# A change to a kernel

A Trainium2 kernel in raw Bass. Each change is traced through the code before it is run; then its result is given, and at the end why.

## The inputs

From the reference program:

~~~python
kernel_name = 'mk_vit_tower_cls_d1_tok_img1024_r4_720e75'
~~~

The reference program's inputs, by name, type and shape:

~~~text
x: float32 [32, 3, 96, 96]
cls_tok: float32 [1, 1, 256]
L0_tok_W: float32 [256, 768]
L0_tok_b: float32 [256]
L0_tok_pos_embd: float32 [1, 36, 256]
L0_attn_Wq: float32 [256, 256]
L0_attn_Wk: float32 [256, 256]
L0_attn_Wv: float32 [256, 256]
L0_attn_Wo: float32 [256, 256]
L0_attn_Wg1: float32 [256, 16]
L0_attn_Wg2: float32 [16, 256]
L0_attn_ln_w: float32 [256]
L0_attn_ln_b: float32 [256]
L0_ffn_gate_weight: float32 [32, 256]
L0_ffn_gate_bias: float32 [32]
L0_ffn_w_gate: float32 [32, 256, 128]
L0_ffn_w_up: float32 [32, 256, 128]
L0_ffn_w_down: float32 [32, 128, 256]
L0_ffn_shared_w_gate: float32 [256, 128]
L0_ffn_shared_w_up: float32 [256, 128]
L0_ffn_shared_w_down: float32 [128, 256]
L0_ffn_anchor_w_gate: float32 [16, 256, 64]
L0_ffn_anchor_w_up: float32 [16, 256, 64]
L0_ffn_anchor_w_down: float32 [16, 64, 256]
~~~

## The kernel

This version passes the check below. Parts that the changes do not touch are left out, as marked.

~~~python
from contextlib import ExitStack
import numpy as np
import concourse.bass as bass
from concourse import mybir
F32 = mybir.dt.float32
I32 = mybir.dt.int32
U32 = mybir.dt.uint32
ALU = mybir.AluOpType
ACT = mybir.ActivationFunctionType
AX = mybir.AxisListType
P = 128
D = 256
KC = D // P
IMAGES, PATCHES = 32, 36
SEQ = PATCHES + 1
TOKENS = IMAGES * SEQ
PC = 3 * 16 * 16 // P
HEADS, HD = 16, 16
TT = 3 * SEQ
TP = 112
TILES = [TT] * (IMAGES // 3) + [IMAGES % 3 * SEQ]
NT = len(TILES)
BLOCKS = [[0, 1], [2, 3], [4, 5], [6, 7], [8, 9], [10]]
# ... lines 24 to 26 left out
FIRST = [tiles[0] * TT for tiles in BLOCKS]
# ... lines 28 to 30 left out
EXPERTS, GROUPS, TOPK = 32, 4, 6
GE = EXPERTS // GROUPS
ANCHORS = 16
LISTS = EXPERTS + ANCHORS
CHOICES = TOPK + 1
RANKED = EXPERTS + 2
TAKEN = 2.0 ** 100
ROUTED_SCALE, ANCHOR_ALPHA = 0.2, 0.1
HIDDEN, ANCHOR_HIDDEN = P, P // 2
UP_COLS, ANCHOR_UP_COLS = KC * 2 * HIDDEN, KC * 2 * ANCHOR_HIDDEN
WX, ANCHOR_WX = UP_COLS + D, ANCHOR_UP_COLS + D
ANCHOR_COLS = ANCHORS * ANCHOR_WX
# ... lines 43 to 58 stand in the diff
def build(nc, pt, wt, posr, brow, wqkv, wo, wg1, wg2, lnwb, gwt, gbias, sgu, sd, wx,
          ident_c, cmask_c, turn_c, parity_c, cs_c, before_c, small_c, out):
    with ExitStack() as ctx:
        def sb(name, shape, dt=F32):
            return ctx.enter_context(nc.sbuf_tensor(name, shape, dt))
        def sem(name):
            return ctx.enter_context(nc.semaphore(name))
        W = sb("W", [P, W_COLS])
# ... lines 67 to 105 left out
        bias_rt = sb("bias_rt", [P, EXPERTS])
        w_sgu = sb("w_sgu", [P, KC, D])
        w_sd = sb("w_sd", [P, D])
        ident = sb("ident", [P, P])
        causal = sb("causal", [TT, TT])
        turn = sb("turn", [P, P])
        parity = sb("parity", [P, 2])
# ... lines 113 to 125 stand in the diff
        e_sb = sb("e_sb", [P, 2 * HEADS * TT])
        energy = e_sb[:, :].rearrange("p (u h t) -> p u h t", u=2, h=HEADS)
        stats = sb("stats", [P, 2, 6])
        mv = sb("mv", [P, 3, 2, 2])
        nwt = sb("nwt", [P, 4, 3, 2])
        nwt_i = nwt[:, :, :, :].bitcast(I32)
        sig = sb("sig", [P, 2, EXPERTS])
# ... lines 133 to 143 left out
        base = sb("base", [P, LISTS])
        warm = sb("warm", [P, 1])
        least = sb("least", [P, 2 * GROUPS])
        fifth = sb("fifth", [P, 2])
        magic = sb("magic", [P, 3, 2])
        rnk = sb("rnk", [P, 2, LISTS])
# ... lines 150 to 164 stand in the diff
            at[0] += n
            assert at[0] <= 2 * HEADS * TT
            return v
        G = later(4 * ROW).rearrange("p (u r) -> p u r", u=4)
        GT = later(2 * D).rearrange("p (u k s) -> p u k s", u=2, k=KC)
        S = later(2 * P).rearrange("p (u s) -> p u s", u=2)
# ... lines 171 to 184 stand in the diff
        emb_ps, h_emb, ln_ok, xn_ok, xnT_ps, xnT_ok = (sem("emb_ps"), sem("h_emb"), sem("ln_ok"), sem("xn_ok"),
                                                        sem("xnT_ps"), sem("xnT_ok"))
        qk_ps, qk_ok, v_ps, v_ok, wg_ps, wg_ok = (sem("qk_ps"), sem("qk_ok"), sem("v_ps"), sem("v_ok"), sem("wg_ps"),
                                                  sem("wg_ok"))
        gate_ps, gate_ok, rot_ps, rope_ok, qh_ok = sem("gate_ps"), sem("gate_ok"), sem("rot_ps"), sem("rope_ok"), sem("qh_ok")
        en_ps, en_ok, av_ps, og_ok, sq_ok = sem("en_ps"), sem("en_ok"), sem("av_ps"), sem("og_ok"), sem("sq_ok")
        wo_ps, h2_ok, x2_ok, x2T_ps, x2T_ok = (sem("wo_ps"), sem("h2_ok"), sem("x2_ok"), sem("x2T_ps"), sem("x2T_ok"))
        rt_ps, rt_ok, ch_ok, ch_done, rank_ps, slot_ok = (sem("rt_ps"), sem("rt_ok"), sem("ch_ok"), sem("ch_done"),
                                                          sem("rank_ps"), sem("slot_ok"))
        su_ps, ss_ok, sh_ok, sd_ps, hs_ok = sem("su_ps"), sem("ss_ok"), sem("sh_ok"), sem("sd_ps"), sem("hs_ok")
        wide_ok, fold_ps, bias_ok, fold_ok = sem("wide_ok"), sem("fold_ps"), sem("bias_ok"), sem("fold_ok")
        dchain = sem("dchain")
        ini, ini_d = sem("ini"), sem("ini_d")
        scat, scat_anchor, empty = sem("scat"), sem("scat_anchor"), sem("empty")
        cols_ok, table_ps, table_ok = sem("cols_ok"), sem("table_ps"), sem("table_ok")
        g_ld = [sem(f"g_ld{u}") for u in range(4)]
# ... lines 201 to 227 stand in the diff
        def patch_view(b):
            lo = PC * FIRST[b]
            return patches[:, lo:lo + PC * SIZES[b]].rearrange("p (c t) -> p c t", c=PC)
        def load_chunk(eng, c):
            n = SIZES[0]
            eng.dma_start(w_patch[:, c, :], wt[:, c, :]).then_inc(chunk[c], 16)
            eng.dma_start(patches[:, c * n:(c + 1) * n], pt[:, c * n:(c + 1) * n]).then_inc(chunk[c], 16)
# ... lines 235 to 243 left out
        def _(sp):
            for c in range(0, PC, 2):
                load_chunk(sp, c)
            for dst, src in ((posb, posr), (brow_sb, brow)):
                sp.dma_start(dst[:, :], src).then_inc(ld["first"], 16)
            for dst, src in ((w_g1, wg1), (w_g2, wg2)):
                sp.dma_start(dst[:, :], src).then_inc(ld["gates"], 16)
            for dst, src in ((ident, ident_c), (small, small_c)):
                sp.dma_start(dst[:, :], src).then_inc(ld["consts"], 16)
            def load_patches(b):
                lo = PC * FIRST[b]
                sp.dma_start(patches[:, lo:lo + PC * SIZES[b]], pt[:, lo:lo + PC * SIZES[b]]).then_inc(ld[f"patch{b}"], 16)
            load_patches(1)
            sp.dma_start(w_qkv[:, :, :], wqkv).then_inc(ld["consts"], 16)
            for dst, src in ((turn, turn_c), (parity, parity_c)):
                sp.dma_start(dst[:, :], src).then_inc(ld["consts"], 16)
            sp.dma_start(cossin[:, :, :], cs_c).then_inc(ld["consts"], 16)
            for dst, src in ((w_o, wo), (ln_wb, lnwb), (w_route, gwt), (w_sgu, sgu)):
                sp.dma_start(dst[:, :, :], src).then_inc(ld["rest"], 16)
            for dst, src in ((causal, cmask_c), (before, before_c), (bias_rt, gbias), (w_sd, sd)):
                sp.dma_start(dst[:, :], src).then_inc(ld["rest"], 16)
            for b in range(2, NB):
                load_patches(b)
# ... lines 267 to 276 stand in the diff
            sp.wait_ge(h2_ok, NT)
            for p in range(LATE_PIECES):
                width = -(-(late[2] - late[1]) // LATE_PIECES)
                lo = late[1] + p * width
                hi = min(lo + width, late[2])
                sp.dma_start(W[:, lo:hi], wx[:, lo:hi]).then_inc(ld["late1"], 16)
# ... lines 283 to 290 stand in the diff
                    sp.wait_ge(meta_ok, i - 3)
                else:
                    sp.wait_ge(av_ps, NT)
                row = entry(mybir.EngineType.SP, 1, i, DUMMY_ROW)
# ... lines 295 to 305 stand in the diff
                sp.dma_start(out_v[:, lo:hi, :], h[0:TP, lo:hi, :]).then_inc(out_st, 16)
            sp.wait_ge(out_st, 16 * len(PIECES[-1]))
# ... lines 308 to 321 stand in the diff
                    pool.indirect_dma_start(rows_d, bass.IndirectOffsetOnAxis(ap=slot[0:n, t, j:j + 1], axis=0),
                                            xrow[0:n, t, :], None).then_inc(done, 16)
            half = CHOICES // 2 + 1
            for b, tiles in enumerate(BLOCKS[:-1]):
                pool.wait_ge(slot_ok, b + 1)
                for t in tiles:
                    scatter(t, [0], scat_anchor)
                for t in tiles:
                    scatter(t, range(1, half if t == NT - 2 else CHOICES), scat)
            pool.wait_ge(slot_ok, NB)
# ... lines 332 to 344 stand in the diff
                t, at = BLOCKS[b][i], i * TT
                if b and lo == 0:
                    pe.wait_ge(ld[f"patch{b}"], 16)
                if i == 0 and b and lo == 0:
# ... lines 349 to 358 left out
            def fold():
                pe.wait_ge(ld["rest"], 16 * 8)
                pe.wait_ge(ini, 5)
# ... lines 362 to 368 left out
            def normed_transposes(b):
# ... lines 370 to 372 left out
                for t in BLOCKS[b]:
                    i, at = within(b, t)
# ... lines 375 to 378 left out
            def project_heads(b):
                n = SIZES[b]
                pe.wait_ge(xnT_ok, b + 1)
                for half in range(2):
                    for c in range(KC):
                        lo = half * D + c * P
# ... lines 385 to 388 left out
            def project_values(b):
                for t in BLOCKS[b]:
                    i, at = within(b, t)
# ... lines 392 to 495 left out
            def shared_up(b):
# ... lines 497 to 501 left out
                elif b < 4:
                    pe.wait_ge(en_ok, 4 * NT)
# ... lines 504 to 510 left out
            def shared_down(b):
# ... lines 512 to 516 left out
                for t in BLOCKS[b]:
                    (i, at), n = within(b, t), TILES[t]
                    m = pe.matmul(down_bank(b)[0:n, i * D:(i + 1) * D], s_hid[:, b % 2, at:at + n], w_sd[:, :],
                                  start=True, stop=True)
# ... lines 521 to 529 stand in the diff
                if j == -1:
                    embed(0, 0)
                    embed(0, 1)
                    gate_weights()
# ... lines 534 to 604 left out
            pe.wait_ge(table_ok, 1)
            pe.wait_ge(hs_ok, NB)
            def turn_rows(i, u):
                pe.wait_ge(g_ld[u % 4], (i - u % 4) * 4 + 16)
# ... lines 609 to 643 stand in the diff
                load_chunk(act, c)
            def widen():
                act.wait_ge(ld["rest"], 16 * 8)
                act.wait_ge(ini, 5)
                for k in range(KC):
                    act.activation(w_ow[:, k, :], w_o[:, k, :], ACT.Copy, scale=ln_wb[:, k, 0:1])
# ... lines 650 to 652 left out
            def fold_bias():
                act.wait_ge(fold_ps, 1)
                act.copy(bias_o[:, :], B[3][:, 0:D]).then_inc(bias_ok, 1)
            def normal(dst, src, t, b, w, done):
                n, i = TILES[t], t - BLOCKS[b][0]
                act.activation(dst, src, ACT.Identity, scale=nwt[0:n, 1, w, i:i + 1], bias=nwt[0:n, 3, w, i:i + 1]).then_inc(done, 1)
# ... lines 659 to 664 left out
            def normed_copy(b):
                act.wait_ge(xnT_ps, b + 1)
                act.copy(xnT[:, :, 0:SIZES[b]], two_chunks(B[1], SIZES[b])).then_inc(xnT_ok, 1)
            def qkv_copies(b):
# ... lines 669 to 673 left out
                for t in BLOCKS[b]:
# ... lines 675 to 677 left out
                    act.copy(v_pad[0:n, i, :, 2 * HD:3 * HD], of_pair[:, :, 1, :]).then_inc(v_ok, 1)
            def gate_tanh(b):
                act.wait_ge(gate_ps, b + 1)
                act.activation(gate_th[:, :, 0:SIZES[b]], two_chunks(B[2], SIZES[b]), ACT.Tanh, scale=0.5).then_inc(gate_ok, 1)
            def split_heads(b):
                act.wait_ge(rope_ok, b + 1)
                for odd in range(2):
                    m = act.activation(q_two[:, odd, :, 0:SIZES[b]], qk[:, 0:KC, 0:SIZES[b]], ACT.Copy,
                                       scale=parity[:, odd:odd + 1])
# ... lines 687 to 694 left out
            def second_copy(b):
                act.wait_ge(x2T_ps, b + 1)
                act.copy(x2T[:, :, FIRST[b]:FIRST[b] + SIZES[b]], two_chunks(B[1], SIZES[b])).then_inc(x2T_ok, 1)
# ... lines 698 to 708 left out
            act.wait_ge(ini, 1)
            act.activation(warm[:, :], ones[:, 0:1], ACT.Silu)
            act.wait_ge(wg_ps, 1)
            act.copy(w_gate[:, :, :].rearrange("p k d -> p (k d)"), B[2][:, 0:KC * D]).then_inc(wg_ok, 1)
            for j in range(0, NB + 1):
                _, ahead, mid, last = stage(j)
# ... lines 715 to 745 left out
            def list_weights(i, anchor):
                size = ANCHOR_WX if anchor else WX
                top = (ANCHOR_COLS if anchor else W_COLS) - size
                return W[:, bass.ds(entry(mybir.EngineType.Activation, 0, i, top), size)]
# ... lines 750 to 782 stand in the diff
            def mark(ins):
                count[0] += 1
                ins.then_inc(dchain, 1)
                return count[0]
            def until(n):
                dve.wait_ge(dchain, n)
            def step(ins):
                until(mark(ins))
# ... lines 791 to 817 left out
            def norms(ahead):
                if ahead is not None:
                    dve.wait_ge(xn_ok, BLOCKS[ahead][-1] + 1)
# ... lines 821 to 823 left out
                dve.scalar_tensor_tensor(nwt[:, 3, 1:3, :], mv[:, 1:3, :, 0], -1.0, nwt[:, 1, 1:3, :],
                                         ALU.mult, ALU.mult).then_inc(ln_ok, 1)
            def choose_eight(b):
# ... lines 827 to 831 left out
                ahead, tie = cmp[0:n, 0, 0:k], cmp[0:n, 1, 0:k]
                dve.wait_ge(rt_ok, b + 1)
                step(dve.tensor_tensor(sct, s, bias_rt[0:n, :].unsqueeze(1).to_broadcast([n, k, EXPERTS]), ALU.add))
                for g in range(GROUPS * k):
                    lo = g % GROUPS * GE
# ... lines 837 to 859 left out
            def take_experts(b):
                k, n = len(BLOCKS[b]), TT
                dve.scalar_tensor_tensor(chosen[0:n, 0:k, 0:EXPERTS], swept[0:n, 0:k, 0:EXPERTS], TAKEN,
                                         ones[0:n, 0:k * EXPERTS].rearrange("p (k e) -> p k e", k=k), ALU.is_equal, ALU.mult)
                return mark(dve.tensor_tensor(ai[0:n, 0:k], ti[0:n, 0:k, 2], unit[0:n, 0:k], ALU.logical_shift_right))
            def anchor_number(b):
                k, n = len(BLOCKS[b]), TT
                return mark(dve.tensor_copy(group_of[0:n, 0:k], ai[0:n, 0:k]))
# ... lines 868 to 874 stand in the diff
                dve.wait_ge(ch_ok, b + 1)
                return mark(dve.tensor_tensor(xrow[0:n, t0:t0 + k, D:D + EXPERTS], chosen[0:n, 0:k, 0:EXPERTS],
                                              sig[0:n, 0:k, :], ALU.mult))
            def weight_sums(b):
                t0, k, n = BLOCKS[b][0], len(BLOCKS[b]), TT
                return mark(dve.reduce_sum(wsum[0:n, 0, 0:k], xrow[0:n, t0:t0 + k, D:D + EXPERTS], axis=AX.X))
# ... lines 881 to 886 left out
            def weights(b):
                t0, k, n = BLOCKS[b][0], len(BLOCKS[b]), TT
                w = xrow[0:n, t0:t0 + k, D:D + EXPERTS]
                dve.tensor_tensor(w, w, wsum[0:n, 1, 0:k].unsqueeze(2).to_broadcast([n, k, EXPERTS]),
                                  ALU.mult).then_inc(ch_done, 1)
# ... lines 892 to 946 left out
            def place(b):
# ... lines 948 to 957 left out
                dve.scalar_tensor_tensor(slot[0:TT, t0:t0 + k, :], top_slots[0:TT, 0:k, :], -1.0,
                                         ones[0:TT, 0:8 * k].rearrange("p (k e) -> p k e", k=k),
                                         ALU.add, ALU.mult).then_inc(slot_ok, 1)
                dve.wait_ge(slot_ok, b + 1)
            def embedded(b):
                dve.wait_ge(emb_ps, b + 1)
                t0, k, n = BLOCKS[b][0], len(BLOCKS[b]), TILES[BLOCKS[b][0]]
                dve.tensor_tensor(h[0:n, t0:t0 + k, :], B[0][0:n, 0:k * D].rearrange("p (k d) -> p k d", k=k),
                                  posb[0:n, :].unsqueeze(1).to_broadcast([n, k, D]), ALU.add).then_inc(h_emb, 1)
# ... lines 967 to 975 left out
            def rope(b):
# ... lines 977 to 988 left out
                dve.tensor_tensor(qk[:, :, 0:n], qk[:, :, 0:n], rp[:, :, 0:n], ALU.add).then_inc(rope_ok, 1)
                dve.wait_ge(rope_ok, b + 1)
            def mask_energy(b, t):
                i, n = t - BLOCKS[b][0], TILES[t]
                for r in range(STRIPS):
                    dve.wait_ge(en_ps, 4 * t + r + 1)
                    dve.tensor_tensor(energy[0:n, i, 4 * r:4 * r + 4, 0:n],
                                      B[4 + r][0:n, 0:4 * n].rearrange("p (h t) -> p h t", h=4),
                                      causal[0:n, 0:n].unsqueeze(1).to_broadcast([n, 4, n]),
                                      ALU.mult).then_inc(en_ok, 1)
            def apply_gate(b):
# ... lines 1000 to 1002 left out
                dve.scalar_tensor_tensor(og[:, :, 0:n], gate_th[:, :, 0:n], 1.0,
                                         B[2][:, 0:KC * BT].rearrange("p (c t) -> p c t", c=KC)[:, :, 0:n],
                                         ALU.add, ALU.mult).then_inc(og_ok, 1)
# ... lines 1006 to 1018 left out
            def add_attention(b):
                for t in BLOCKS[b]:
                    i, n = t - BLOCKS[b][0], TILES[t]
                    dve.scalar_tensor_tensor(h[0:n, t, :], B[3 + 4 * i][0:n, 0:D], nwt[0:n, 1, 0, i:i + 1], h[0:n, t, :],
                                             ALU.mult, ALU.add).then_inc(h2_ok, 1)
# ... lines 1024 to 1031 left out
            def shared_mult(b):
# ... lines 1033 to 1036 left out
                dve.tensor_tensor(s_hid[:, b % 2, 0:n], s_gate[:, b % 2, 0:n], up_bank(b)[:, BT:BT + n],
                                  ALU.mult).then_inc(sh_ok, 1)
            def shared_add(b):
# ... lines 1040 to 1042 left out
                dve.tensor_tensor(rows, down_bank(b)[0:n, 0:k * D].rearrange("p (k d) -> p k d", k=k), rows, ALU.add).then_inc(hs_ok, 1)
# ... lines 1044 to 1060 left out
            dve.wait_ge(ini, 5)
            step(dve.tensor_tensor(posb[:, :], posb[:, :], brow_sb[:, :], ALU.add))
            for j in range(-1, NB + 1):
                coming, ahead, mid, last = stage(j)
# ... lines 1065 to 1100 left out
                if 0 < j < NB:
                    norms(ahead)
                if ahead is not None and j > 0:
                    add_bias(ahead)
            shared_mult(2)
# ... lines 1106 to 1174 stand in the diff
                    m = dve.tensor_tensor(h[0:TP, lo:hi, :], h[0:TP, lo:hi, :], sums[:, c, lo:hi, :], ALU.add)
                    if c == CH - 1:
                        m.then_inc(fin_ok, 1)
                if c < CH - 1:
                    step(m)
def host_layout(a):
# ... lines 1181 to 1190 left out
    def lists(gate, up, down):
        n, _, hidden = gate.shape
# ... lines 1193 to 1208 left out
def constants():
    tok = np.arange(TT)
    img, pos = tok // SEQ, tok % SEQ
    causal = ((img[:, None] == img[None]) & (pos[None] >= pos[:, None])).astype(np.float32)
    inv = (1.0 / np.float32(10000.0) ** (np.arange(0, HD, 2, dtype=np.float32) / np.float32(HD))).astype(np.float32)
    ang = np.arange(SEQ).astype(np.float32)[:, None] * inv[None]
    cos, sin = np.cos(ang).T, np.sin(ang).T
    cs = np.stack([np.concatenate([cos, cos], 0), np.concatenate([-sin, sin], 0)], 1)
    cs = np.tile(cs, (P // HD, 1, 1))
    row = np.arange(P)
# ... lines 1219 to 1231 stand in the diff
    import concourse.bacc as bacc
    from concourse.bass_utils import run_bass_kernel_spmd
    nc = bacc.Bacc("TRN2", target_bir_lowering=False, num_devices=1)
    arrays, args = {}, {}
    for name, a in {**host_layout(inputs), **constants()}.items():
# ... lines 1237 to 1243 stand in the diff
    return rows[:TOKENS].reshape(IMAGES, SEQ, D)
~~~

## The check

Each version is built for the chip and then run in the instruction-level simulator with its race detector on. The run must end, and the outputs must be finite and agree with the reference within bounds. A version can fail by a data race, a semaphore race, a deadlock, NaN or inf, wrong values, a read of memory that it has not written, or a refusal by the build. The simulator fills memory that was never written with NaN and refuses most reads of bytes that still belong to an earlier tile.

## Change 1, to the kernel above

~~~diff
--- before.py
+++ after.py
@@ -43,16 +43,37 @@
 W_COLS = EXPERTS * WX + ANCHOR_COLS
 LIST_ROWS = TOKENS
 DUMMY_ROW = LISTS * LIST_ROWS
-ROW = D + LISTS + 1
+ALPHA_COL, TOKEN_COL = D + EXPERTS, D + EXPERTS + 1
+ROW = TOKEN_COL + 1
 ROUTED_TILES = (TOKENS * TOPK + EXPERTS * (P - 1)) // P
-ANCHOR_TILES = (TOKENS + ANCHORS * (P - 1)) // P
+ANCHOR_PACKED = -(-TOKENS // P)
+ANCHOR_TILES = ANCHOR_PACKED + ANCHORS - 1
 XT = ROUTED_TILES + ANCHOR_TILES
 CH = 4
-FILL_ROW = NT * TP
-SUM_ROWS = 11 * P
+RING = D + 1
+SUM_ROWS = NT * TP
+SPARE_ROW = SUM_ROWS + 16
+SUMS = SPARE_ROW + 2 * 96
+LEAD, BODY, TURNS = 16, 12, 7
+FIRST_ROUTED = 9
+def is_anchor(i):
+    return 0 <= i < FIRST_ROUTED or (LEAD <= i < XT and (i - LEAD) % BODY in (2, 8))
+def anchors_before(i):
+    return sum(is_anchor(k) for k in range(i))
+def routed_before(i):
+    return i - anchors_before(i)
+def adds_before(i):
+    return sum(not is_anchor(k) for k in range(i % CH, i, CH))
+def in_turn(fn, u, j):
+    return fn(u) if j is None else j * (fn(u + BODY) - fn(u)) + (2 * fn(u) - fn(u + BODY))
 EARLY_COLS = 19482
+TRI4 = 3 * LISTS
+SMALL = TRI4 + 20
 PIECES = [[(0, NT)], [(0, NT)], [(0, 6), (6, NT)], [(0, 4), (4, 7), (7, 9), (9, 10), (10, NT)]]
-assert FILL_ROW + P <= SUM_ROWS
+LAST_CHAINS = [1, 2, 3, 0]
+assert SUMS % 96 == 0 and SUMS >= SPARE_ROW + P
+assert sum(is_anchor(i) for i in range(XT)) == ANCHOR_TILES
+assert not any(is_anchor(i) for i in range(FIRST_ROUTED, LEAD + 2)) and is_anchor(FIRST_ROUTED - 1)
 LATE_PIECES = 10
 BIG = 3.0e38
 assert CH == 4 == len(PIECES) and XT % CH == 0
@@ -113,13 +134,15 @@
         cossin = sb("cossin", [P, 2, SEQ])
         before = sb("before", [P, P])
         ones = sb("ones", [P, P])
-        small = sb("small", [P, 3 * LISTS + 16 + 2])
-        iota_l, base0, tri4, pcol = (small[:, 0:LISTS], small[:, LISTS:2 * LISTS],
-                                     small[:, 2 * LISTS:2 * LISTS + 16], small[:, 2 * LISTS + 16:2 * LISTS + 17])
-        w_start = small[:, 2 * LISTS + 17:3 * LISTS + 17]
+        small = sb("small", [P, SMALL])
+        of_lists = small[:, 0:3 * LISTS].rearrange("p (q l) -> p q l", q=3)
+        iota_a, base0, tri4 = small[:, LISTS:LISTS + ANCHORS], small[:, 2 * LISTS:3 * LISTS], small[:, TRI4:TRI4 + 16]
+        pcol, number, of_anchor, spare_row = (small[:, TRI4 + 16 + q:TRI4 + 17 + q] for q in range(4))
+        ring = sb("ring", [P, ANCHOR_PACKED * RING])
         h = sb("h", [P, NT, D])
         xrow = sb("xrow", [P, NT, ROW])
-        xrow_i = xrow[:, :, :].bitcast(I32)
+        token_row = sb("token_row", [P, NT + 1], I32)
+        spare = sb("spare", [P, 2, ANCHOR_PACKED])
         x2T = sb("x2T", [P, KC, TOKENS])
         s_gate = sb("s_gate", [P, 2, BT])
         s_hid = sb("s_hid", [P, 2, BT])
@@ -150,15 +173,12 @@
         claimed = sb("claimed", [P, 2, LISTS])
         top_slots = sb("top_slots", [P, 2, 8])
         slot = sb("slot", [P, NT, 8], I32)
-        dups = sb("dups", [P, P])
         wsum = sb("wsum", [P, 2, 2])
-        cnt_i = sb("cnt_i", [P, LISTS], I32)
-        tabf = sb("tabf", [P, 6, LISTS])
-        tcol = sb("tcol", [P, 8])
-        table = sb("table", [1, 3, P], I32)
-        fresh = sb("fresh", [P, P])
+        cnt_i = sb("cnt_i", [P, 2, LISTS], I32)
+        tcol = sb("tcol", [P, 16])
+        table = sb("table", [1, 4, P], I32)
+        valid = turn
         padrow = sb("padrow", [P, ROW])
-        padrow_i = padrow[:, :].bitcast(I32)
         at = [0]
         def later(n):
             v = e_sb[:, at[0]:at[0] + n]
@@ -171,14 +191,16 @@
         H = later(2 * P).rearrange("p (u s) -> p u s", u=2)
         UPW = sb("UPW", [P, 2, UP_COLS])
         Y = later(4 * D).rearrange("p (u s) -> p u s", u=4)
-        G_i = G.bitcast(I32)
+        tabf = e_sb[:, 0:18 * LISTS].rearrange("p (q l) -> p q l", q=18)
+        edges = later(2 * P).rearrange("p (u s) -> p u s", u=2)
         wcol = sb("wcol", [P, XT])
         tok_of = sb("tok_of", [P, XT], I32)
         tok = sb("tok", [P, CH], I32)
+        tok_anchor = sb("tok_anchor", [P, ANCHOR_PACKED], I32)
         sums = W[0:TP, 0:CH * NT * D].rearrange("p (c t d) -> p c t d", c=CH, t=NT)
         B = [ctx.enter_context(nc.psum_tensor(f"B{i}", [P, 512], F32)) for i in range(8)]
         rows_d = nc.dram_tensor("rows_d", [DUMMY_ROW + P, ROW], F32).ap()
-        sums_d = [nc.dram_tensor(f"sums{c}_d", [SUM_ROWS, D], F32).ap() for c in range(CH)]
+        sums_d = [nc.dram_tensor(f"sums{c}_d", [SUMS, D], F32).ap() for c in range(CH)]
         ld = {n: sem(f"ld_{n}") for n in ["first", "gates", "consts", "rest", "lists", "late0", "late1"] +
               [f"patch{b}" for b in range(1, NB)]}
         chunk = [sem(f"chunk{c}") for c in range(PC)]
@@ -201,27 +223,18 @@
         T_ps, gt_ok, U_ps, silu_ok, H_ok, upw_ok, D_ps, Y_ok = (
             sem("T_ps"), sem("gt_ok"), sem("U_ps"), sem("silu_ok"), sem("H_ok"), sem("upw_ok"), sem("D_ps"), sem("Y_ok"))
         added = [sem(f"added{c}") for c in range(CH)]
-        meta_ok = sem("meta_ok")
+        meta_ok, acc_ok, tok_ok, ring_ok, ids_ok = sem("meta_ok"), sem("acc_ok"), sem("tok_ok"), sem("ring_ok"), sem("ids_ok")
         fin_ld = [[sem(f"fin_ld{c}_{q}") for q in range(len(PIECES[c]))] for c in range(CH)]
         fin_ok, out_st = sem("fin_ok"), sem("out_st")
         block = ctx.enter_context(nc.Block())
-        def is_anchor(i, anchor):
-            return i < ANCHOR_TILES if isinstance(i, int) else anchor
         def groups(eng, body):
-            def straight(lo, hi):
-                for i in range(lo, hi):
-                    body(i, i, i < ANCHOR_TILES)
-            def loop(lo, hi, anchor):
-                with eng.Fori(lo // 4, hi // 4) as j:
-                    for u in range(4):
-                        body(4 * j + u, u + 4, anchor)
-            last_anchor = (ANCHOR_TILES - 2) // 4 * 4
-            first_routed = -(-(ANCHOR_TILES + 1) // 4) * 4
-            straight(0, 4)
-            loop(4, last_anchor, True)
-            straight(last_anchor, first_routed)
-            loop(first_routed, XT - 4, False)
-            straight(XT - 4, XT)
+            for i in range(LEAD):
+                body(i, i, None)
+            with eng.Fori(1, TURNS + 1) as j:
+                for q in range(BODY):
+                    body(BODY * j + q, LEAD + q, j)
+            for i in range(LEAD + BODY * TURNS, XT):
+                body(i, i, None)
         def entry(engine, q, i, top):
             return nc.values_load(table[0:1, q, bass.ds(i, 1)], engines=(engine,), min_val=0, max_val=top,
                                   skip_runtime_bounds_check_because="the table is computed within these bounds")
@@ -267,10 +280,13 @@
             sp.wait_ge(ini, 5)
             sp.dma_start(rows_d[0:DUMMY_ROW, :].rearrange("(l r) n -> r l n", r=LIST_ROWS)[0:P, :, :],
                          padrow[:, :].unsqueeze(1).to_broadcast([P, LISTS, ROW])).then_inc(empty, 16)
+            lo = EXPERTS * LIST_ROWS - P
+            sp.dma_start(rows_d[lo:lo + ANCHORS * LIST_ROWS, :].rearrange("(l r) n -> r l n", r=LIST_ROWS)[0:P, :, :],
+                         padrow[:, :].unsqueeze(1).to_broadcast([P, ANCHORS, ROW])).then_inc(empty, 16)
             sp.dma_start(W[:, 0:late[0]], wx[:, 0:late[0]]).then_inc(ld["lists"], 16)
             for c in range(CH):
-                sp.dma_start(sums_d[c].rearrange("(a p) n -> p a n", p=P),
-                             padrow[:, 0:D].unsqueeze(1).to_broadcast([P, SUM_ROWS // P, D])).then_inc(ini_d, 16)
+                sp.dma_start(sums_d[c].rearrange("(p a) n -> p a n", p=96),
+                             padrow[0:96, 0:D].unsqueeze(1).to_broadcast([96, SUMS // 96, D])).then_inc(ini_d, 16)
             sp.dma_start(rows_d[DUMMY_ROW:DUMMY_ROW + P, :], padrow[:, :]).then_inc(ini_d, 16)
             sp.wait_ge(h_emb, NB)
             sp.dma_start(W[:, late[0]:late[1]], wx[:, late[0]:late[1]]).then_inc(ld["late0"], 16)
@@ -283,8 +299,8 @@
             sp.wait_ge(scat_anchor, 16 * NT)
             sp.wait_ge(ini_d, 16 * (CH + 1))
             sp.wait_ge(table_ok, 1)
-            def load_rows(i, u, anchor):
-                if isinstance(i, int) and i == ANCHOR_TILES:
+            def load_rows(i, u, j):
+                if isinstance(i, int) and i == FIRST_ROUTED:
                     sp.wait_ge(scat, 16 * NT * TOPK)
                 if not isinstance(i, int) or i >= 4:
                     sp.wait_ge(T_ps, i - 3)
@@ -295,11 +311,11 @@
                 sp.dma_start(G[:, u % 4, :], rows_d[bass.ds(row, P), :]).then_inc(g_ld[u % 4], 16)
             groups(sp, load_rows)
             sp.wait_ge(D_ps, XT)
-            for c in range(CH):
-                sp.wait_ge(added[c], 16 * (XT // CH))
-                by_partition = sums_d[c][0:FILL_ROW, :].rearrange("(p t) n -> p t n", t=NT)
-                for q, (lo, hi) in enumerate(PIECES[c]):
-                    sp.dma_start(sums[:, c, lo:hi, :], by_partition[:, lo:hi, :]).then_inc(fin_ld[c][q], 16)
+            for k, c in enumerate(LAST_CHAINS):
+                sp.wait_ge(added[c], 16 * (adds_before(XT + c) + (ANCHOR_PACKED if k == CH - 1 else 0)))
+                by_partition = sums_d[c][1:SUM_ROWS + 1, :].rearrange("(p t) n -> p t n", t=NT)
+                for q, (lo, hi) in enumerate(PIECES[k]):
+                    sp.dma_start(sums[:, k, lo:hi, :], by_partition[:, lo:hi, :]).then_inc(fin_ld[k][q], 16)
             out_v = out.rearrange("(p t) n -> p t n", t=NT)
             for q, (lo, hi) in enumerate(PIECES[-1]):
                 sp.wait_ge(fin_ok, q + 1)
@@ -308,14 +324,18 @@
         @block.gpsimd
         def _(pool):
             pool.memset(ones[:, :], 1.0).then_inc(ini, 1)
-            pool.memset(padrow[:, 0:ROW - 1], 0.0)
-            pool.iota(padrow_i[:, ROW - 1:ROW], pattern=[[0, 1]], base=FILL_ROW, channel_multiplier=1).then_inc(ini, 1)
-            pool.memset(xrow[:, :, D + EXPERTS:D + LISTS], ANCHOR_ALPHA)
-            pool.iota(xrow_i[:, :, ROW - 1], pattern=[[1, NT]], base=0, channel_multiplier=NT).then_inc(ini, 1)
+            pool.memset(padrow[:, 0:TOKEN_COL], 0.0)
+            pool.memset(xrow[:, :, ALPHA_COL:TOKEN_COL], ANCHOR_ALPHA)
+            pool.iota(token_row[:, 0:NT], pattern=[[1, NT]], base=1, channel_multiplier=NT)
+            pool.iota(token_row[:, NT:NT + 1], pattern=[[0, 1]], base=SPARE_ROW, channel_multiplier=1).then_inc(ids_ok, 1)
+            pool.wait_ge(ids_ok, 1)
+            pool.tensor_copy(padrow[:, TOKEN_COL:ROW], token_row[:, NT:NT + 1]).then_inc(ini, 1)
+            pool.tensor_copy(xrow[:, :, TOKEN_COL], token_row[:, 0:NT]).then_inc(ini, 1)
             pool.memset(h[:, :, :], 0.0).then_inc(ini, 1)
             pool.memset(v_pad[:, :, :, :], 0.0).then_inc(ini, 1)
+            pool.memset(ring[:, :], 0.0).then_inc(ring_ok, 1)
             pool.wait_ge(ini, 5)
-            pool.wait_ge(empty, 16)
+            pool.wait_ge(empty, 32)
             def scatter(t, choices, done):
                 n = TILES[t]
                 for j in choices:
@@ -332,13 +352,22 @@
             scatter(NT - 1, [0], scat_anchor)
             for t in (NT - 2, NT - 1):
                 scatter(t, range(half if t == NT - 2 else 1, CHOICES), scat)
-            def add_rows(i, u, anchor):
+            def add_rows(i, u, j):
+                if is_anchor(u):
+                    return
                 c = u % CH
-                pool.wait_ge(Y_ok, i + 1)
+                pool.wait_ge(Y_ok, in_turn(routed_before, u, j) + 1)
                 pool.nop(nofuse=True)
                 pool.indirect_dma_start(sums_d[c], bass.IndirectOffsetOnAxis(ap=tok[:, c:c + 1], axis=0),
                                         Y[:, c, :], None, compute_op=ALU.add).then_inc(added[c], 16)
             groups(pool, add_rows)
+            c = LAST_CHAINS[-1]
+            pool.wait_ge(acc_ok, ANCHOR_TILES)
+            pool.wait_ge(tok_ok, 1)
+            pool.wait_ge(added[c], 16 * adds_before(XT + c))
+            for t in range(ANCHOR_PACKED):
+                pool.indirect_dma_start(sums_d[c], bass.IndirectOffsetOnAxis(ap=tok_anchor[:, t:t + 1], axis=0),
+                                        ring[:, t * RING:t * RING + D], None, compute_op=ALU.add).then_inc(added[c], 16)
         @block.tensor
         def _(pe):
             def embed(b, i, lo=0, hi=PC):
@@ -521,9 +550,10 @@
                 m.then_inc(sd_ps, 1)
             def table_rows():
                 pe.wait_ge(cols_ok, 1)
-                for q in range(3):
-                    pe.matmul(B[6][0:1, q * P:(q + 1) * P], tcol[:, q:q + 1], ident[:, :], start=True, stop=True)
-                pe.matmul(B[6][:, 3 * P:4 * P], ones[:, :], dups[:, :], start=True, stop=True).then_inc(table_ps, 1)
+                for q, column in enumerate((0, 8, 1, 9)):
+                    pe.matmul(B[6][0:1, q * P:(q + 1) * P], tcol[:, column:column + 1], ident[:, :], start=True, stop=True)
+                pe.matmul(B[1][:, 0:2 * P], ones[:, :], edges[:, :, :].rearrange("p a b -> p (a b)"),
+                          start=True, stop=True).then_inc(table_ps, 1)
             for j in range(-1, NB + 1):
                 coming, ahead, mid, last = stage(j)
                 tiles = BLOCKS[mid] if mid is not None else []
@@ -609,35 +639,37 @@
                 for k in range(KC):
                     m = pe.transpose(B[u % 2][:, k * P:(k + 1) * P], G[:, u % 4, k * P:(k + 1) * P], ident[:, :])
                 m.then_inc(T_ps, 1)
-            def up(i, u, anchor):
+            def up(i, u):
                 pe.wait_ge(gt_ok, i + 1)
                 pe.wait_ge(upw_ok, i + 1)
-                parts = 1 if anchor else 2
+                parts = 1 if is_anchor(u) else 2
                 for m in range(parts):
                     for k in range(KC):
                         at = (k * parts + m) * P
                         mm = pe.matmul(B[2 + u % 2][:, m * P:(m + 1) * P], UPW[:, u % 2, at:at + P], GT[:, u % 2, k, :],
                                        start=k == 0, stop=k == KC - 1)
                 mm.then_inc(U_ps, 1)
-            def down(i, u, anchor):
+            def down(i, u):
+                anchor = is_anchor(u)
                 size, at = (ANCHOR_WX, ANCHOR_UP_COLS) if anchor else (WX, UP_COLS)
                 e = entry(mybir.EngineType.PE, 0, i, (ANCHOR_COLS if anchor else W_COLS) - size)
-                if isinstance(i, int) and i == ANCHOR_TILES:
+                if isinstance(i, int) and i == FIRST_ROUTED:
                     pe.wait_ge(ld["late0"], 16)
                     pe.wait_ge(ld["late1"], 16 * LATE_PIECES)
                 pe.wait_ge(H_ok, i + 1)
-                pe.matmul(B[6 + u % 2][:, 0:D], H[:, u % 2, :], W[:, bass.ds(e, size)][:, at:at + D],
+                n = ANCHOR_HIDDEN if anchor else HIDDEN
+                pe.matmul(B[6 + u % 2][:, 0:D], H[0:n, u % 2, :], W[0:n, bass.ds(e, size)][:, at:at + D],
                           start=True, stop=True).then_inc(D_ps, 1)
-            def list_tile(i, u, anchor):
-                up(i, u, anchor)
+            def list_tile(i, u, j):
+                up(i, u)
                 if not isinstance(i, int) or i + 2 < XT:
                     turn_rows(i + 2, u + 2)
                 if not isinstance(i, int) or i >= 1:
-                    down(i - 1, u - 1, is_anchor(i - 1, anchor))
+                    down(i - 1, u - 1)
             turn_rows(0, 0)
             turn_rows(1, 1)
             groups(pe, list_tile)
-            down(XT - 1, XT - 1, False)
+            down(XT - 1, XT - 1)
         @block.scalar
         def _(act):
             for c in range(1, PC, 2):
@@ -750,33 +782,34 @@
             def copy_up(weights, u, anchor):
                 n = ANCHOR_UP_COLS if anchor else UP_COLS
                 act.copy(UPW[:, u % 2, 0:n], weights[:, 0:n]).then_inc(upw_ok, 1)
-            def hidden_silu(i, u, anchor):
-                n = ANCHOR_HIDDEN if anchor else HIDDEN
-                ahead = not isinstance(i, int) or i + 2 < XT
-                if isinstance(i, int) and i + 2 == ANCHOR_TILES:
+            def hidden_silu(i, u, j):
+                n = ANCHOR_HIDDEN if is_anchor(u) else HIDDEN
+                ahead = j is not None or i + 2 < XT
+                if j is None and i + 2 == FIRST_ROUTED:
                     act.wait_ge(ld["late0"], 16)
                     act.wait_ge(ld["late1"], 16 * LATE_PIECES)
                 if ahead:
-                    weights = list_weights(i + 2, is_anchor(i + 2, anchor))
+                    weights = list_weights(i + 2, is_anchor(u + 2))
                 act.wait_ge(U_ps, i + 1)
                 act.activation(S[0:n, u % 2, :], B[2 + u % 2][0:n, 0:P], ACT.Silu).then_inc(silu_ok, 1)
                 if ahead:
-                    copy_up(weights, u + 2, is_anchor(i + 2, anchor))
-                if not isinstance(i, int) or i >= 1:
-                    weigh(i - 1, u - 1)
-            def weigh(i, u):
+                    copy_up(weights, u + 2, is_anchor(u + 2))
+                if u > 0 and not is_anchor(u - 1):
+                    weigh(i - 1, u - 1, j)
+            def weigh(i, u, j):
+                c = u % CH
                 act.wait_ge(D_ps, i + 1)
                 act.wait_ge(meta_ok, i + 1)
-                if not isinstance(i, int) or i >= CH:
-                    act.wait_ge(added[u % 4], (i - u % 4) * (16 // CH))
-                act.copy(tok[:, u % 4:u % 4 + 1], tok_of[:, bass.ds(i, 1)])
-                act.activation(Y[:, u % 4, :], B[6 + u % 2][:, 0:D], ACT.Copy, scale=wcol[:, bass.ds(i, 1)]).then_inc(Y_ok, 1)
+                if adds_before(u) > 0:
+                    act.wait_ge(added[c], 16 * in_turn(adds_before, u, j))
+                act.copy(tok[:, c:c + 1], tok_of[:, bass.ds(i, 1)])
+                act.activation(Y[:, c, :], B[6 + u % 2][:, 0:D], ACT.Copy, scale=wcol[:, bass.ds(i, 1)]).then_inc(Y_ok, 1)
             act.wait_ge(ld["lists"], 16)
             act.wait_ge(table_ok, 1)
             copy_up(list_weights(0, True), 0, True)
             copy_up(list_weights(1, True), 1, True)
             groups(act, hidden_silu)
-            weigh(XT - 1, XT - 1)
+            weigh(XT - 1, XT - 1, None)
         @block.vector
         def _(dve):
             count = [0]
@@ -868,7 +901,7 @@
             def take_anchors(b):
                 k, n = len(BLOCKS[b]), TT
                 dve.tensor_tensor(chosen[0:n, 0:k, EXPERTS:LISTS], group_of[0:n, 0:k].unsqueeze(2).to_broadcast([n, k, ANCHORS]),
-                                  iota_l[0:n, 0:ANCHORS].unsqueeze(1).to_broadcast([n, k, ANCHORS]),
+                                  iota_a[0:n, :].unsqueeze(1).to_broadcast([n, k, ANCHORS]),
                                   ALU.is_equal).then_inc(ch_ok, 1)
             def raw_weights(b):
                 t0, k, n = BLOCKS[b][0], len(BLOCKS[b]), TT
@@ -1106,69 +1139,119 @@
             choose(NB - 1)
             shared_add(2)
             place(NB - 1)
-            counts, tiles_of, ends, starts, mine, t5 = (tabf[:, q, :] for q in range(6))
-            list_c, row_c, weight_c, start_c, over_c, base_c, used_c, dup_c = (tcol[:, q:q + 1] for q in range(8))
+            E = EXPERTS
+            lead, row_start, counts, behind = (tabf[:, q, :] for q in range(4))
+            row_end, starts, ends, mine, t5, many, new = (tabf[:, q, :] for q in range(4, 11))
+            picked = tabf[:, 11:18, :]
+            list_c, weight_c, base_c, lead_c, start_c, count_c, behind_c, used_c, row_c, place_c, lo_c, hi_c, t_c, shift_c, \
+                from_c, to_c = (tcol[:, q:q + 1] for q in range(16))
             step(dve.scalar_tensor_tensor(counts, base[:, :], -1.0, base0, ALU.add, ALU.subtract))
-            step(dve.tensor_scalar(cnt_i[:, :], counts, float(P - 1), None, ALU.add))
-            step(dve.tensor_scalar(cnt_i[:, :], cnt_i[:, :], 7, None, ALU.logical_shift_right))
-            step(dve.tensor_copy(tiles_of, cnt_i[:, :]))
-            dve.tensor_tensor_scan(ends[:, 0:EXPERTS], ones[:, 0:EXPERTS], tiles_of[:, 0:EXPERTS],
-                                   float(ANCHOR_TILES), ALU.mult, ALU.add)
-            step(dve.tensor_tensor_scan(ends[:, EXPERTS:LISTS], ones[:, 0:ANCHORS], tiles_of[:, EXPERTS:LISTS],
-                                        0.0, ALU.mult, ALU.add))
-            step(dve.tensor_tensor(starts, ends, tiles_of, ALU.subtract))
+            step(dve.tensor_scalar(cnt_i[:, 0, :], counts, float(P - 1), None, ALU.add))
+            step(dve.tensor_scalar(cnt_i[:, 0, :], cnt_i[:, 0, :], 7, 7, ALU.logical_shift_right, ALU.logical_shift_left))
+            dve.tensor_copy(mine[:, 0:E], cnt_i[:, 0, 0:E])
+            step(dve.tensor_copy(mine[:, E:LISTS], counts[:, E:LISTS]))
+            dve.tensor_tensor_scan(row_end[:, 0:E], ones[:, 0:E], mine[:, 0:E], 0.0, ALU.mult, ALU.add)
+            step(dve.tensor_tensor_scan(row_end[:, E:LISTS], ones[:, E:LISTS], mine[:, E:LISTS], 0.0, ALU.mult, ALU.add))
+            dve.tensor_scalar(cnt_i[:, 0, :], row_end, float(P - 1), None, ALU.add)
+            step(dve.tensor_tensor(row_start, row_end, mine, ALU.subtract))
+            step(dve.tensor_copy(cnt_i[:, 1, :], row_start))
+            step(dve.tensor_scalar(cnt_i[:, :, :], cnt_i[:, :, :], 7, None, ALU.logical_shift_right))
+            dve.memset(new[:, 0:1], 0.0)
+            dve.tensor_copy(ends, cnt_i[:, 0, :])
+            step(dve.tensor_copy(lead, cnt_i[:, 1, :]))
+            dve.tensor_tensor(new[:, 1:LISTS], lead[:, 1:LISTS], lead[:, 0:LISTS - 1], ALU.is_equal)
+            dve.scalar_tensor_tensor(behind, lead, -float(P), row_start, ALU.mult, ALU.add)
+            step(dve.tensor_tensor(t5, ends, lead, ALU.subtract))
+            step(dve.scalar_tensor_tensor(many, counts, 0.0, t5, ALU.is_gt, ALU.mult))
+            dve.tensor_tensor_scan(ends[:, 0:E], ones[:, 0:E], many[:, 0:E], float(ANCHOR_TILES), ALU.mult, ALU.add)
+            dve.tensor_tensor_scan(ends[:, E:LISTS], ones[:, E:LISTS], many[:, E:LISTS], 0.0, ALU.mult, ALU.add)
+            step(dve.scalar_tensor_tensor(t5, new, -1.0, behind, ALU.add, ALU.mult))
+            step(dve.tensor_tensor(starts, ends, many, ALU.subtract))
+            dve.tensor_tensor_scan(behind[:, 0:E], new[:, 0:E], t5[:, 0:E], 0.0, ALU.mult, ALU.add)
+            step(dve.tensor_tensor_scan(behind[:, E:LISTS], new[:, E:LISTS], t5[:, E:LISTS], 0.0, ALU.mult, ALU.add))
             shared_mult(3)
-            dve.tensor_scalar(mine, starts, pcol, None, ALU.is_le)
-            step(dve.tensor_scalar(t5, ends, pcol, None, ALU.is_gt))
-            step(dve.tensor_tensor(mine, mine, t5, ALU.mult))
-            step(dve.tensor_scalar(counts, counts, -float(P), 0.0, ALU.add, ALU.max))
+            dve.tensor_tensor(lead, lead, starts, ALU.subtract)
+            step(dve.tensor_scalar(t5, ends, number, None, ALU.is_gt))
+            step(dve.scalar_tensor_tensor(mine, starts, number, t5, ALU.is_le, ALU.mult))
             dve.reduce_sum(used_c, mine, axis=AX.X)
-            for col, of_list in ((start_c, starts), (over_c, counts), (base_c, base0), (weight_c, iota_l), (list_c, w_start)):
-                step(dve.tensor_tensor(t5, mine, of_list, ALU.mult))
-                step(dve.reduce_sum(col, t5, axis=AX.X))
-            step(dve.tensor_tensor(dup_c, pcol, start_c, ALU.subtract))
-            step(dve.tensor_scalar(dup_c, dup_c, float(P), None, ALU.mult))
-            step(dve.tensor_tensor(row_c, dup_c, over_c, ALU.min))
-            step(dve.tensor_tensor(dup_c, dup_c, row_c, ALU.subtract))
-            step(dve.tensor_tensor(row_c, row_c, base_c, ALU.add))
-            step(dve.tensor_scalar(used_c, used_c, -float(DUMMY_ROW), float(DUMMY_ROW), ALU.mult, ALU.add))
-            dve.tensor_tensor(row_c, row_c, used_c, ALU.add)
-            dve.tensor_scalar(dups[:, :], ident[:, :], dup_c, None, ALU.mult)
+            dve.tensor_tensor(picked[:, 0:3, :], of_lists, mine.unsqueeze(1).to_broadcast([P, 3, LISTS]), ALU.mult)
+            step(dve.tensor_tensor(picked[:, 3:7, :], tabf[:, 0:4, :], mine.unsqueeze(1).to_broadcast([P, 4, LISTS]), ALU.mult))
+            step(dve.reduce_sum(tcol[:, 0:7], picked, axis=AX.X))
+            step(dve.scalar_tensor_tensor(t_c, lead_c, number, used_c, ALU.add, ALU.mult))
+            dve.scalar_tensor_tensor(place_c, t_c, float(RING), of_anchor, ALU.mult, ALU.mult)
+            step(dve.scalar_tensor_tensor(lo_c, t_c, -float(P), start_c, ALU.mult, ALU.add))
+            dve.tensor_scalar(from_c, lo_c, 0.0, None, ALU.is_lt)
+            step(dve.tensor_scalar(hi_c, lo_c, count_c, float(P), ALU.add, ALU.min))
+            step(dve.scalar_tensor_tensor(t_c, hi_c, -1.0, behind_c, ALU.mult, ALU.subtract))
+            step(dve.scalar_tensor_tensor(t_c, t_c, float(P), from_c, ALU.add, ALU.mult))
+            dve.tensor_scalar(used_c, used_c, -float(DUMMY_ROW), float(DUMMY_ROW), ALU.mult, ALU.add)
+            step(dve.tensor_tensor(shift_c, t_c, behind_c, ALU.add))
+            dve.scalar_tensor_tensor(from_c, lo_c, 0.0, shift_c, ALU.max, ALU.add)
+            dve.tensor_tensor(base_c, base_c, used_c, ALU.add)
+            dve.tensor_tensor(t_c, lo_c, shift_c, ALU.add)
+            step(dve.tensor_tensor(to_c, hi_c, shift_c, ALU.add))
+            dve.tensor_scalar(edges[:, 0, :], ident[:, :], from_c, None, ALU.mult)
+            dve.tensor_scalar(edges[:, 1, :], ident[:, :], to_c, None, ALU.mult)
+            dve.tensor_tensor(row_c, base_c, t_c, ALU.subtract)
             dve.tensor_scalar(weight_c, weight_c, float(D), None, ALU.add).then_inc(cols_ok, 1)
             shared_mult(4)
             shared_add(3)
             dve.wait_ge(table_ps, 1)
-            dve.tensor_copy(table[:, :, :].rearrange("p a b -> p (a b)"), B[6][0:1, 0:3 * P])
-            dve.tensor_scalar(fresh[:, :], B[6][:, 3 * P:4 * P], pcol, None, ALU.is_le).then_inc(table_ok, 1)
+            dve.tensor_copy(table[:, :, :].rearrange("p a b -> p (a b)"), B[6][0:1, 0:4 * P]).then_inc(table_ok, 1)
+            step(dve.tensor_scalar(edges[:, :, :].rearrange("p a b -> p (a b)"), B[1][:, 0:2 * P], pcol, None, ALU.is_gt))
+            step(dve.tensor_tensor(valid[:, :], edges[:, 1, :], edges[:, 0, :], ALU.subtract))
             dve.wait_ge(table_ok, 1)
             shared_mult(5)
             shared_add(4)
             shared_add(5)
+            def place_of(i):
+                return entry(mybir.EngineType.DVE, 3, i, (ANCHOR_PACKED - 1) * RING)
             def take_rows(i, v):
-                dyn = not isinstance(i, int)
+                at = entry(mybir.EngineType.DVE, 2, i, ALPHA_COL)
+                mask = valid[:, bass.ds(i, 1)]
+                if is_anchor(v):
+                    token = ring[:, bass.ds(place_of(i) + D, 1)]
                 dve.wait_ge(T_ps, i + 1)
-                if dyn or i >= 2:
+                if not isinstance(i, int) or i >= 2:
                     dve.wait_ge(U_ps, i - 1)
                 dve.tensor_copy(GT[:, v % 2, :, :].rearrange("p k s -> p (k s)"), B[v % 2][:, 0:D]).then_inc(gt_ok, 1)
-                at = entry(mybir.EngineType.DVE, 2, i, ROW - 1)
-                dve.tensor_tensor(wcol[:, bass.ds(i, 1)], G[:, v % 4, bass.ds(at, 1)], fresh[:, bass.ds(i, 1)], ALU.mult)
-                dve.tensor_copy(tok_of[:, bass.ds(i, 1)], G_i[:, v % 4, ROW - 1:ROW]).then_inc(meta_ok, 1)
-            def hidden(i, u, anchor):
+                dve.tensor_tensor(wcol[:, bass.ds(i, 1)], G[:, v % 4, bass.ds(at, 1)], mask, ALU.mult)
+                if is_anchor(v):
+                    if not isinstance(i, int) or i >= 1:
+                        dve.wait_ge(meta_ok, i)
+                    dve.scalar_tensor_tensor(token, G[:, v % 4, TOKEN_COL:ROW], mask, token, ALU.mult, ALU.add).then_inc(meta_ok, 1)
+                else:
+                    dve.tensor_copy(tok_of[:, bass.ds(i, 1)], G[:, v % 4, TOKEN_COL:ROW]).then_inc(meta_ok, 1)
+            def accumulate(i, v, j):
+                total = ring[:, bass.ds(place_of(i), D)]
+                dve.wait_ge(D_ps, i + 1)
+                dve.wait_ge(meta_ok, i + 1)
+                if anchors_before(v) > 0:
+                    dve.wait_ge(acc_ok, in_turn(anchors_before, v, j))
+                dve.scalar_tensor_tensor(total, B[6 + v % 2][:, 0:D], wcol[:, bass.ds(i, 1)], total,
+                                         ALU.mult, ALU.add).then_inc(acc_ok, 1)
+            def hidden(i, u, j):
                 dve.wait_ge(silu_ok, i + 1)
-                if anchor:
-                    if isinstance(i, int) and i < 2:
-                        dve.memset(H[ANCHOR_HIDDEN:P, u % 2, :], 0.0)
+                if is_anchor(u):
                     n = ANCHOR_HIDDEN
                     ups = B[2 + u % 2][n:2 * n, 0:P]
                 else:
                     n = HIDDEN
                     ups = B[2 + u % 2][:, P:2 * P]
                 dve.tensor_tensor(H[0:n, u % 2, :], S[0:n, u % 2, :], ups, ALU.mult).then_inc(H_ok, 1)
-                if not isinstance(i, int) or i + 2 < XT:
+                if is_anchor(u - 1):
+                    accumulate(i - 1, u - 1, j)
+                if j is not None or i + 2 < XT:
                     take_rows(i + 2, u + 2)
+            dve.wait_ge(ring_ok, 1)
             take_rows(0, 0)
             take_rows(1, 1)
             groups(dve, hidden)
+            dve.wait_ge(meta_ok, XT)
+            tokens = ring[:, :].rearrange("p (t r) -> p t r", r=RING)[:, :, D]
+            step(dve.tensor_scalar(spare[:, 0, :], tokens, 0.0, spare_row, ALU.is_equal, ALU.mult))
+            step(dve.tensor_tensor(spare[:, 1, :], spare[:, 0, :], tokens, ALU.add))
+            dve.tensor_copy(tok_anchor[:, :], spare[:, 1, :]).then_inc(tok_ok, 1)
             for c in range(CH):
                 for q, (lo, hi) in enumerate(PIECES[c]):
                     dve.wait_ge(fin_ld[c][q], 16)
@@ -1219,13 +1302,15 @@
     turn = (row[:, None] == (row[None] ^ (HD // 2))).astype(np.float32)
     parity = (row[:, None] // HD % 2 == np.arange(2)[None]).astype(np.float32)
     before = np.triu(np.ones((P, P), np.float32), 1)
-    small = np.zeros((P, 3 * LISTS + 16 + 2), np.float32)
-    small[:, 0:LISTS] = np.arange(LISTS)
-    small[:, LISTS:2 * LISTS] = np.arange(LISTS) * LIST_ROWS
-    small[:, 2 * LISTS:2 * LISTS + 16] = np.tril(np.ones((GROUPS, GROUPS)), -1).ravel()
-    small[:, 2 * LISTS + 16] = np.arange(P)
-    small[:, 2 * LISTS + 17:3 * LISTS + 17] = [ANCHOR_COLS + e * WX if e < EXPERTS else (e - EXPERTS) * ANCHOR_WX
-                                               for e in range(LISTS)]
+    small = np.zeros((P, SMALL), np.float32)
+    small[:, 0:LISTS] = [ANCHOR_COLS + e * WX if e < EXPERTS else (e - EXPERTS) * ANCHOR_WX for e in range(LISTS)]
+    small[:, LISTS:2 * LISTS] = np.minimum(np.arange(LISTS), EXPERTS)
+    small[:, 2 * LISTS:3 * LISTS] = np.arange(LISTS) * LIST_ROWS
+    small[:, TRI4:TRI4 + 16] = np.tril(np.ones((GROUPS, GROUPS)), -1).ravel()
+    small[:, TRI4 + 16] = row
+    small[:, TRI4 + 17] = [anchors_before(i) if is_anchor(i) else ANCHOR_TILES + routed_before(i) for i in row]
+    small[:, TRI4 + 18] = [is_anchor(i) for i in row]
+    small[:, TRI4 + 19] = SPARE_ROW + row
     return dict(ident_c=np.eye(P, dtype=np.float32), cmask_c=causal, turn_c=turn, parity_c=parity, cs_c=cs.astype(np.float32),
                 before_c=before, small_c=small)
 def kernel(**inputs):
@@ -1237,7 +1322,7 @@
         a = np.ascontiguousarray(a)
         arrays[f"in_{name}"] = a
         args[name] = nc.dram_tensor(f"in_{name}", a.shape, mybir.dt.from_np(a.dtype), kind="ExternalInput").ap()
-    out = nc.dram_tensor("out_h", (FILL_ROW, D), F32, kind="ExternalOutput").ap()
+    out = nc.dram_tensor("out_h", (SUM_ROWS, D), F32, kind="ExternalOutput").ap()
     build(nc, **args, out=out)
     r = run_bass_kernel_spmd(nc, [arrays], core_ids=[0])
     rows = r.results[0]["out_h"].reshape(TP, NT, D)[:TT].transpose(1, 0, 2).reshape(NT * TT, D)
~~~

### Trace

1. The diff, hunk by hunk.
 - Constants: ANCHOR_PACKED, LEAD/BODY/TURNS = 16/12/7, FIRST_ROUTED = 9, `in_turn`, SPARE_ROW, SUMS.
 - SBUF: `small` is re-cut; `ring`, `token_row`, `spare`, `tok_anchor` and `edges` are new; `valid` aliases `turn`; `tabf` moves into `e_sb`.
 - Semaphores acc_ok, tok_ok, ring_ok, ids_ok are added. `groups` becomes 16 straight bodies, a 7-trip loop of 12, then a straight tail.
 - SP: a second `empty` DMA, the sums fill, `load_rows`, the final loads by LAST_CHAINS.
 - Pool: the token iota and copies, the ring memset, `add_rows` skipping anchors, 10 closing adds.
 - PE: `table_rows` with 4 rows and B[1]; `up`/`down` pick the kind from u.
 - ACT: `hidden_silu` and `weigh` use u and j.
 - DVE: the table arithmetic, `take_rows`, `accumulate`, the token finish.
 - Host: `small` contents and the `out` size.

2. Constants. TOKENS = 32·37 = 1184, so ANCHOR_PACKED = 10 and ANCHOR_TILES = 25. ROUTED_TILES = (7104 + 4064)//128 = 87, so XT = 112. Anchors: 9 in the lead, plus 2 per 12 over positions 16..111 (8 periods), 16 more: 25, as asserted. SUM_ROWS = 1232, SPARE_ROW = 1248, SUMS = 1440 = 15·96. The largest pad token, 1248 + 127 = 1375, lies inside 1440. These asserts hold.

3. Does an anchor tile read rows of `rows_d` that nobody wrote? `row_c = base_c - t_c` can fall before the list's first row. For a list starting inside a packed tile, `t_c` is 0..127, so the window covers up to 127 rows before the base and at most 128 after. The first empty DMA writes rows 0..127 of each list; the second starts at `EXPERTS * LIST_ROWS - P` and writes the 128 rows before each anchor base. A continued list that ends in the tile has shift 128 − hi, so its window ends at the count. Pool waits `empty, 32` before any scatter. Closed.

4. Are unused table entries safe? `mine` is all zero, so t, lo, hi and shift are 0, the row is DUMMY_ROW, and from = to = 0. The mask column is 0, the place is 0, and adding zero to ring place 0 changes nothing. DUMMY_ROW's pad is covered by `ini_d`. Closed.

5. `ring` is memset by Pool before `ring_ok`, and DVE waits `ring_ok, 1` before `take_rows(0, 0)`. Pool fills `token_row` and waits on ids_ok before copying from it. Both iotas and copies keep each core on its own partitions. Closed.

6. The loop in `groups`. The straight part runs `body(i, i, None)` for i = 0..15. Then `with eng.Fori(1, TURNS + 1) as j:` runs `body(BODY * j + q, LEAD + q, j)`. First trip, j = 1, q = 0: i = 12 and u = 16. Is j perhaps counted otherwise? The removed loop used `eng.Fori(lo // 4, hi // 4)` with `body(4 * j + u, u + 4, ...)`; for lo = 4 its first j was 1 and its i was 4, so j takes its start value. `in_turn` says the same: at j = 1 it gives fn(u), the count for position 16 + q. Thus trip 1 is meant for tiles 16..27, yet i runs 12..23. Last trip, j = 7: i = 84..95, where positions 88..99 are due. The tail then starts at 100. Tiles 12..15 are repeated and 96..99 never appear as i.

7. Does something else make up the four? `entry(..., i, ...)`, `wcol[:, bass.ds(i, 1)]` and every `i + 1` wait use i unchanged. The body count is still 16 + 84 + 12 = 112, so semaphore totals come out, and the waits inside the loop are four tiles too low instead of unreachable. Nothing printed adds LEAD − BODY = 4.

8. The consequence in `load_rows`, at u = 16, i = 12. It writes `G[:, u % 4, :]`, slot 0, after `sp.wait_ge(T_ps, i - 3)` = 9 and `sp.wait_ge(meta_ok, i - 3)` = 9. The previous occupant of slot 0 is tile 12, whose transposes produce T_ps = 13 and whose metadata reads produce meta_ok = 13. SP's strongest earlier wait was for tile 15: T_ps and meta_ok ≥ 12. So load 16 can be issued with T_ps = 12, while tile 12 in slot 0 has not been transposed and its weight and token columns have not been read by DVE. Nothing orders that DMA write against those reads.

9. Is load 16 even ordered after load 12's write? Both are SP DMAs into slot 0, and T_ps = 12 covers only tiles 0..11. The Trainium skill's page on DMA says that two DMAs on one queue are not ordered and that only the completion semaphore orders them. SP does not wait on g_ld[0]. So there is also a write-write overlap. Both also increment g_ld[0], so PE's wait for 64 at tile 12 could be met by mixed increments, a semaphore race from the same cause.

10. The read side, in `turn_rows(i + 2, u + 2)` at q = 0: i = 14, u = 18. The wait is `g_ld[2]` ≥ (14 − 2)·4 + 16 = 64, which four loads give; slot 2's fifth load needs 80. PE therefore transposes `G[:, 2, :]` with the load for position 18 possibly in flight.
 In `up`, `gt_ok` ≥ 13 and `upw_ok` ≥ 13 are already met after 16 tiles, so GT and UPW can be read while DVE and ACT write them. B[2 + u % 2] is likewise written by PE and read by ACT under U_ps waits four too low, a PSUM conflict.

11. Values would also be wrong: at u = 18 the kind is anchor, but the entry is number 14, a routed one; tiles 96..99 are never consumed. Loads land late, after the overlap. No wait exceeds what is produced, so a deadlock does not follow.

12. Weighing. The table arithmetic, padding and ring set-up close on their waits. The loop index is four too low on every engine on every trip, so the first trip lets SP refill G slots under their readers on any schedule the waits admit, and PE reads slots before their load. This unordered access comes ahead of the wrong sums. The semaphore race on g_ld is a secondary form of the same fault. The forecast is a data race.

Verdict before the run: it fails with a data race (chance of passing: 4 in 100).

### Result

The version failed with a data race.

~~~text
RaceCondition: Single-core race (core 0)
WRITE(e_sb) without proper synchronization with prior op READ(e_sb) which is PE instruction #712, but this WRITE is only synchronized with PE instructions through #707. The current op is SDMA packets on HWDGE queue of SP (qSPDynamicHW) engines 0,1,2,3,4,5,6,7,8,9,10,11,12,13,14,15 (#64 on engine 0).
Prior Instruction I-2143 :  PE Matmult wait:S[g_ld0]>=64 out=[dt.float32@B0_set:[[512, 128], [1, 128]]] in=[dt.float32@ident_set:[[128, 128], [1, 128]], dt.float32@e_sb_set:[[3552, 128], [1, 128]]] start_tensor_calc=True stop_tensor_calc=True is_transpose=True tile_size=(128, 128) tile_position=(0, 0) 
Current Instruction I-287 :  SP DMACopy out=[dt.float32@e_sb_set:[[3552, 128], [1, 290]], R64[SP_bcreg0_lo:SP_bcreg0_hi]] in=[dt.float32@rows_d_set:R[SP_tmp_285][[290, 128], [1, 290]], R64[SP_bcreg0_lo:SP_bcreg0_hi]] queue=qSPDynamicHW mode=Copy oob_is_err=True cce_op=AluOpType.bypass single_packet=False ant_dge_precooked=True  update:S[g_ld0]+=16
~~~

## Trying a fix

Steps 6 and 8: `S[g_ld0]>=64` marks PE #712 as tile 12's transpose, `(12 - 0) * 4 + 16`. SP's 290-column write to `e_sb` is covered only through PE #707. The index needs LEAD - BODY = 4 more, supplied once in `groups`, for every engine.

~~~diff
--- before.py
+++ after.py
@@ -233,5 +233,5 @@
             with eng.Fori(1, TURNS + 1) as j:
                 for q in range(BODY):
-                    body(BODY * j + q, LEAD + q, j)
+                    body(BODY * j + (LEAD - BODY + q), LEAD + q, j)
             for i in range(LEAD + BODY * TURNS, XT):
                 body(i, i, None)
~~~

Now j = 1 gives tiles 16 to 27 and j = 7 gives 88 to 99, so the tail at 100 follows on. Load 16 waits for T_ps and meta_ok of 13, and table entry, kind and `in_turn` count agree on every trip. No buffer or total changes. What remains is a fault that the first stop hid: the ring sums, the ten closing adds or the packed-row masks. Those waits appear complete by count, so a pass is likely. Chance of passing: 85 in 100.

The patched version passed the check.

The pass confirms the index correction: with the loop on tiles 16 to 99 the race is gone, and the faults feared in the ring sums, closing adds and masks did not show; the patched version was not run on a chip. The patch cures the fault. It gives up nothing of the change, and since all engines share `groups`, no other place needs mending.

## Why change 1 failed

The deciding rule comes from the code: a slot may be refilled only by a write that is ordered after the last reads of it, which `load_rows` gets from its waits on T_ps and meta_ok. Before the change both loops passed `4 * j + u`, the true tile number, so `i - 3` covered the tile that last held the slot. The position `u + 4` equalled it on the first trip of the first loop only; elsewhere it agreed modulo 4, which was enough to pick the slot. A chip would be harmed too: loop indices 12..15 repeat while SP never loads 96..99.

The trace in hindsight. Step 8 decided it, resting on the index found in step 6.

Step 7 is false in part: "the waits inside the loop are four tiles too low". Those built with `in_turn` (Y_ok, added, acc_ok) are exact, since at j = 1 `in_turn` gives fn(u). Only waits on i are low.

Step 11's "tiles 96..99 are never consumed" holds for their rows, which SP never loads. It does not extend to their table entries: `take_rows(i + 2, u + 2)` uses entries 96 and 97 at i = 94 and 95.

The result settles the read-before-refill doubt of step 8. The g_ld and PSUM faults of steps 9 and 10 and the wrong sums of step 11 were never reached, because the run stopped at the race; the corrected index removes their cause in the patched version.

To carry over. When an unrolled loop body receives both a running index and a position, put in the first trip's counter value and check that the index carries on from the tiles before the loop, and that the position agrees with it in all that the body takes from the position, here slot, kind and count; then compare each slot-reuse wait with the count left by that slot's previous tile.
